# A change to a kernel

A Trainium2 kernel in raw Bass. Each change is traced through the code before it is run; then its result is given, and at the end why.

## The inputs

From the reference program:

~~~python
kernel_name = 'mk_gnn_preln_d2_gnn_r8_5fbe4b'
~~~

The reference program's inputs, by name, type and shape:

~~~text
x: float32 [1250, 512]
src: int32 [40000]
dst: int32 [40000]
edge_attr_512: float32 [40000, 512]
L0_gnn_Wm: float32 [512, 512]
L0_gnn_bm: float32 [512]
L0_gnn_Wu: float32 [512, 1024]
L0_gnn_bu: float32 [512]
L0_gnn_gamma: float32 [512]
L0_gnn_beta: float32 [512]
L1_gnn_W1: float32 [512, 1024]
L1_gnn_b1: float32 [1024]
L1_gnn_W2: float32 [1024, 512]
L1_gnn_b2: float32 [512]
L1_gnn_eps: float32 [1]
~~~

## The kernel

This version passes the check below. Parts that the changes do not touch are left out, as marked.

~~~python
from contextlib import ExitStack
import concourse.bass as bass
from concourse import mybir
F32 = mybir.dt.float32
F32R = mybir.dt.float32r
BF16 = mybir.dt.bfloat16
I32 = mybir.dt.int32
U16 = mybir.dt.uint16
ALU = mybir.AluOpType
ACT = mybir.ActivationFunctionType
AX = mybir.AxisListType
P = 128
SUB = 4
SLOTS = 4
HOTS = 3
SUM_HOTS = 3
TURNS = 2
W = 22
QUAD = 32
EPS = 1e-5
COUNT_MAX = 4096
PREP_SPANS = 4
PREP_KEYS = 11
PREP_OFFS = 15
PREP_ALL = 17
def gnn_kernel(nc, x, src, dst, edge, Wm, bm, Wu, bu, gamma, beta, W1, b1, W2, b2, eps, out):
    N, D = x.shape
    E = edge.shape[0]
    HID = W1.shape[1]
    NT = -(-N // P)
    NP = NT * P
    TAIL = N - (NT - 1) * P
    FC = D // P
    KC = HID // P
    GE = SUB * P
    NG = -(-E // GE)
    ETAIL = E - (NG - 1) * GE
    GP = NG + 1
    HB = NT
    KW = HB * W
    AW = NP + W
    SWD = NP + QUAD
    QS = [(0, 512), (512, 512), (1024, 256)]
    NQ = len(QS)
    WU_ORDER = list(range(FC, 2 * FC)) + list(range(FC))
    assert ETAIL % 2 == 0 and ETAIL <= GE // 2 and D == GE and FC == 4 and sum(n for _, n in QS) == NP
    assert len(QS) == 3 and QS[2][1] * 2 == 512 and KW <= 256 and NT == 10
    EAGER = 2
    COUNTED = [min(NG, (4 * (n + 1) + 2) // 3) for n in range(NG)]
    COUNTS = [list(range(COUNTED[n - 1] if n else 0, COUNTED[n])) for n in range(NG)]
    FULL = COUNTED.index(NG)
    H0_AT = list(range(2, 2 + NT))
    T_AT = [4, 5, 6, 10, 11, 15, 16, 20, 21, 25]
    U_AT = [7, 12, 17, 22, 27, 32, 37, 42, 47, 52]
    HH_AT = [FULL - 3 + b for b in range(NT)]
    ASIDE = {n: ("product", EAGER + n) for n in range(FC + 1 - EAGER)}
    ASIDE |= {T_AT[b]: ("transpose", b) for b in range(NT)} | {U_AT[b]: ("u1", b) for b in range(NT)}
    ASIDE_ORDER = [("product", k) for k in range(EAGER)] + [ASIDE[n] for n in sorted(ASIDE)]
    ASIDE_BANK = {what: 6 + n % 2 for n, what in enumerate(ASIDE_ORDER)}
    GEN_AT = 29
    SMALL_AT = 16
    assert len(ASIDE) == FC + 1 - EAGER + 2 * NT and U_AT[-1] + 2 < FULL and GEN_AT not in ASIDE and GEN_AT - 1 not in ASIDE
    EARLY = FULL + 1
    FOLD_AT = FULL + 1
    CONV_AT = FULL + 1
    PIECE_AT = FULL + 2
    DEG_AT = PIECE_AT + 6
    HAS_AT = DEG_AT + 1
    OUT_AT = PIECE_AT + NT
    PIECES = [(q, c) for q in range(NQ) for c in range(NT)]
    IN_LOOP = NG - PIECE_AT
    assert IN_LOOP <= 2 * NT and HAS_AT + NT <= NG and DEG_AT < OUT_AT
    DEG_BANK = 2
    CHUNK_BANK = [0, 1, 4, 5]
    at = [-(-nc.sbuf_base // 64) * 64]
    def place(name, shape, dt, offset=None):
        size = mybir.dt.size(dt)
        for n in shape[1:]:
            size *= n
        if offset is None:
            offset = at[0]
            at[0] += -(-size // 32) * 32
        return nc.alloc_sbuf_tensor_at(name, shape, dt, offset=offset), offset
    X, x_at = place("X", [P, NT, D], F32)
    Hl, _ = place("Hl", [P, NT, D], F32R, x_at)
    Hh, _ = place("Hh", [P, NT, D], F32R)
    U, u_at = place("U", [P, NT, D], F32)
    A16, a16_at = place("A16", [P, HB, AW], U16)
    aggT, agg_at = place("aggT", [P, FC, SWD], F32)
    Wu1T, w1_at = place("Wu1T", [P, FC, D], F32)
    CT, _ = place("CT", [P, FC, D], F32)
    W1s, _ = place("W1s", [P, FC, HID], F32, w1_at)
    W2s, _ = place("W2s", [P, KC, D], F32, a16_at)
    WuN, _ = place("WuN", [P, FC, 2 * D], F32, agg_at)
# ... lines 95 to 99 left out
    TB = 3
    xt = [place(f"xt{i}", [P, D], F32, w1_at + i * 2048)[0] for i in range(TB)]
    PAIRS = -(-NG // 2)
# ... lines 103 to 111 left out
    AR, _ = place("AR", [P, NT, NP], F32R, stream_at)
# ... lines 113 to 141 left out
    gammaB, _ = place("gammaB", [P, D], F32)
    buB, bu_at = place("buB", [P, D], F32)
    betaB, _ = place("betaB", [P, D], F32, bu_at)
    cbB, cb_at = place("cbB", [P, D], F32)
# ... lines 146 to 161 left out
    nunc, _ = place("nunc", [1, 2], I32)
    stats, _ = place("stats", [P, NT, 6], F32)
    mv, _ = place("mv", [P, NT, 2], F32)
    mv2, _ = place("mv2", [P, NT, 2], F32)
    ve, _ = place("ve", [P, NT], F32)
    ve2, _ = place("ve2", [P, NT], F32)
    rs, _ = place("rs", [P, NT], F32)
    rs2, _ = place("rs2", [P, NT], F32)
    rs0, _ = place("rs0", [P, NT], F32)
    nb0, _ = place("nb0", [P, NT], F32)
    nb, _ = place("nb", [P, NT], F32)
    degs, _ = place("degs", [P, NT], F32)
    rdeg, _ = place("rdeg", [P, NT], F32)
    has, _ = place("has", [P, NT], F32)
    assert at[0] <= nc.sbuf_usable_end, at[0] - nc.sbuf_usable_end
    ctx = ExitStack()
    with ctx:
        ps = ctx.enter_context(nc.psum_tensor("ps", [P, 8, 512], F32))
        def sem(name):
            return ctx.enter_context(nc.semaphore(name))
        add_step = sem("add_step")
        agg_done = sem("agg_done")
        banks_zero = sem("banks_zero")
        bm_in = sem("bm_in")
        bmB_done = sem("bmB_done")
        bu_in = sem("bu_in")
        c_mm = sem("c_mm")
        cb_done = sem("cb_done")
        centered = sem("centered")
        consts = sem("consts")
        conv = sem("conv")
        counts_done = sem("counts_done")
        deg_mm = sem("deg_mm")
        counts_zero = sem("counts_zero")
        ct_done = sem("ct_done")
        ct_mm = sem("ct_mm")
        deg_step = sem("deg_step")
        eps_ready = sem("eps_ready")
        extra_add = sem("extra_add")
        extra_conv = sem("extra_conv")
        extra_mm = sem("extra_mm")
        extra_ready = sem("extra_ready")
        fold_step = sem("fold_step")
        g_ready = sem("g_ready")
        gen_add = sem("gen_add")
        gen_ea_in = sem("gen_ea_in")
        gen_hot = sem("gen_hot")
        gen_mm = sem("gen_mm")
        gen_out = sem("gen_out")
        gen_prep = sem("gen_prep")
        gen_step = sem("gen_step")
# ... lines 213 to 233 left out
        late_in = sem("late_in")
        ln0 = sem("ln0")
        low0_ready = sem("low0_ready")
        most_ready = sem("most_ready")
# ... lines 238 to 264 left out
        blocks_turned = sem("blocks_turned")
        u1_done = sem("u1_done")
        u1_mm = sem("u1_mm")
        ve1_ready = sem("ve1_ready")
        ve2_ready = sem("ve2_ready")
        ve_ready = sem("ve_ready")
        w1_in = sem("w1_in")
        w2_in = sem("w2_in")
# ... lines 273 to 289 left out
        TP = ETAIL // 2
        GEN = NG * (1 + HB)
        @block.sync
        def _(sp):
# ... lines 294 to 299 left out
            for n in range(NG):
# ... lines 301 to 307 left out
                    sp.wait_ge(pads_set, 3)
                    sp.dma_start(X[:, 0:NT - 1, :], x[0:(NT - 1) * P, :].rearrange("(b p) d -> p b d", p=P)).then_inc(x_in, 16)
                    sp.dma_start(X[0:TAIL, NT - 1, :], x[(NT - 1) * P:N, :]).then_inc(x_in, 16)
                    sp.dma_start(bmC[:], bm.rearrange("(m p) -> p m", p=P), allow_slow_non_contiguous=True).then_inc(bm_in, 16)
                if n == SLOTS - 1:
                    sp.dma_start(buB[:], bu.rearrange("(a d) -> a d", a=1).broadcast_to([P, D])).then_inc(bu_in, 16)
                if n == SMALL_AT:
                    sp.dma_start(b1C[:], b1.rearrange("(k p) -> p k", p=P), allow_slow_non_contiguous=True).then_inc(small_in, 16)
                if n == SMALL_AT + 4:
                    sp.dma_start(epsC[:], eps.rearrange("(a d) -> a d", a=1).broadcast_to([P, 1])).then_inc(small_in, 16)
                if n == SMALL_AT + 8:
                    sp.dma_start(gammaB[:], gamma.rearrange("(a d) -> a d", a=1).broadcast_to([P, D])).then_inc(late_in, 16)
                if n == GEN_AT + 2:
                    sp.wait_ge(prep, PREP_ALL)
                    uncovered = sp.value_load(nunc[0:1, 0:1], min_val=0, max_val=2 * E)
                    with sp.If(uncovered > 0):
                        sp.wait_ge(gen_turned, 2)
                        with sp.Fori(0, NT) as b:
                            with sp.Fori(0, NG - 1) as g:
                                sp.wait_ge(gen_mm, b * GEN + g + 1)
                                sp.dma_start(genE[:].rearrange("p (h j) d -> p h j d", h=2),
                                             edge_g[bass.ds(g, 1)].rearrange("g p h j d -> (g p) h j d")).then_inc(gen_ea_in, 16)
                            sp.wait_ge(gen_mm, b * GEN + NG)
                            sp.dma_start(genE[0:TP, 0:2, :], edge_tail).then_inc(gen_ea_in, 16)
                        sp.nop()
            sp.wait_ge(u1_done, NT)
            sp.dma_start(betaB[:], beta.rearrange("(a d) -> a d", a=1).broadcast_to([P, D])).then_inc(late_in, 16)
            sp.wait_ge(deg_step, 3 + NT)
            sp.dma_start(b2B[:], b2.rearrange("(a d) -> a d", a=1).broadcast_to([P, D])).then_inc(late_in, 16)
            sp.wait_ge(most_ready, 2)
            def load_x(b):
                if b >= TB:
                    sp.wait_ge(x1_ready, b - TB + 1)
                rows = P if b < NT - 1 else TAIL
                sp.dma_start(xt[b % TB][0:rows, :], x[b * P:b * P + rows, :]).then_inc(xt_in[b % TB], 16)
            for b in range(NT):
                load_x(b)
            sp.wait_ge(x1_ready, NT)
            sp.wait_ge(c_mm, NT)
            sp.dma_start(W1s[:], W1.rearrange("(f p) h -> p f h", p=P)).then_inc(w1_in, 16)
            sp.wait_ge(conv, NT)
            sp.wait_ge(past_large, 1)
            sp.dma_start(W2s[:], W2.rearrange("(k p) d -> p k d", p=P)).then_inc(w2_in, 16)
            for b in range(NT):
                rows = P if b < NT - 1 else TAIL
                sp.wait_ge(y_done, b + 1)
                sp.dma_start(out[b * P:b * P + rows, :], U[0:rows, b, :]).then_inc(stored, 16)
            sp.wait_ge(stored, 16 * NT)
        @block.gpsimd
        def _(pool):
            nc.gpsimd.memset(dst_i[:], NP - 1).then_inc(pads_set, 1)
# ... lines 359 to 368 left out
            pool.wait_ge(consts, 3)
            pool.wait_ge(ve_ready, 1)
            nc.gpsimd.tensor_tensor(rs0[:], ve[:], mhalf[:], ALU.pow).then_inc(rs_ready, 1)
            def low_h0(b):
                pool.wait_ge(hi0_ready, b + 1)
                pool.wait_ge(hT_mm, b + 1)
                nc.gpsimd.tensor_tensor(Hl[:, b, :], X[:, b, :], Hh[:, b, :].bitcast(F32), ALU.subtract).then_inc(low0_ready, 1)
            def add_sums_of(n):
                _, loaded = nc.values_load_multi_w_load_instructions(
                    offrow[0:1, n * 4:n * 4 + 2].bitcast(I32), engines=(mybir.EngineType.Pool,), min_val=0, max_val=(NP << 16) - 1,
                    skip_runtime_bounds_check_because="a pair of least indices of nodes")
                for half, first in enumerate((loaded[0] & 0xFFFF, loaded[0] >> 16)):
                    first = nc.s_assert_within(first, 0, NP - 1, skip_runtime_bounds_check_because="each is the least of indices of nodes")
                    cols = aggT[:, :, bass.ds(first, W)]
                    if half == 0:
                        pool.wait_ge(turned_out, n + 1)
                    if n > 0 or half > 0:
                        pool.wait_ge(early_step, n * 2 + half)
                    sums = turned_sums[n % TURNS][:].rearrange("p (f q) -> p f q", f=FC)[:, :, half * QUAD:half * QUAD + W]
                    nc.gpsimd.tensor_tensor(cols, sums, cols, ALU.add).then_inc(early_step, 1)
# ... lines 389 to 399 left out
            for k in range(NT + 1):
                if k < NT:
                    pool.wait_ge(ve1_ready, k + 1)
                    nc.gpsimd.tensor_tensor(rs[:, k:k + 1], ve[:, k:k + 1], mhalf[:, 0:1], ALU.pow).then_inc(rs1_ready, 1)
                if k > 0:
                    b = k - 1
# ... lines 406 to 417 left out
        def _(act):
# ... lines 419 to 421 left out
            def wuT(n):
                k = WU_ORDER[n]
                act.wait_ge(wuT_mm, n + 1)
                nc.scalar.copy(Wu1T[:, k, :] if k < FC else Wu2T[:, k - FC, :], ps[:, 6 + n % 2, :]).then_inc(wuT_done, 1)
            def product_out(k):
                act.wait_ge(ct_mm, k + 1)
                nc.scalar.copy(CT[:, k, :], ps[:, ASIDE_BANK["product", k], :]).then_inc(ct_done, 1)
            def zero_counts(first, last):
                words = A16[:, first:last, :].bitcast(F32)
                nc.scalar.activation(words, iotaF[:, 0:1].rearrange("p (a b) -> p a b", a=1).broadcast_to(list(words.shape)), ACT.Copy,
                                     scale=0.0).then_inc(counts_zero, 1)
            act.wait_ge(consts, 1)
            zero_counts(0, HB // 2)
            for n in range(2 * FC):
                wuT(n)
            zero_counts(HB // 2, HB)
            def packed_copy(n):
                act.wait_ge(sums_done, n + 1)
                if n >= TURNS:
                    act.wait_ge(turned, n - TURNS + 1)
                nc.scalar.copy(packed_sums[n % TURNS][:], ps[:, n % 2, 0:D // 2]).then_inc(packed_out, 1)
            def turned_copy(n):
                act.wait_ge(turned, n + 1)
                if n >= TURNS:
                    act.wait_ge(early_step, (n - TURNS + 1) * 2)
                nc.scalar.copy(turned_sums[n % TURNS][:], ps[:, 2 + n % 2, 0:D // 2]).then_inc(turned_out, 1)
            def h0(b):
                if b == 0:
                    act.wait_ge(nb_ready, 1)
                nc.scalar.activation(X[:, b, :], X[:, b, :], ACT.Relu, bias=nb0[:, b:b + 1], scale=rs0[:, b:b + 1]).then_inc(h0_ready, 1)
            def transposed_h0(b):
                act.wait_ge(hT_mm, b + 1)
                nc.scalar.copy(U[:, b, :], ps[:, ASIDE_BANK["transpose", b], :]).then_inc(hT_done, 1)
            def high_h0(b):
                act.wait_ge(h0_ready, b + 1)
                nc.scalar.copy(Hh[:, b, :], X[:, b, :]).then_inc(hi0_ready, 1)
            def piece_conv(i):
                q, c = PIECES[i]
                if i == 0:
                    act.wait_ge(add_step, 2 * NG)
                if q == 1:
                    act.wait_ge(piece_mm, c + 1)
                if q == 2:
                    act.wait_ge(piece_mm, 2 * NT)
                start, cols = QS[q]
                nc.scalar.copy((ARd if q == 2 else ARc)[:, c, :], A16[:, c, start:start + cols]).then_inc(piece_ready, 1)
            product_out(0)
            act.wait_ge(prep, PREP_OFFS)
            act.dma_start(offrow[:].rearrange("a (g k) -> a g k", k=4), offs[0:NG, :]).then_inc(offs_in, 16)
            nc.scalar.activation(aggT[:], iotaF[:, 0:1].rearrange("p (a b) -> p a b", a=1).broadcast_to([P, FC, SWD]), ACT.Copy, scale=0.0).then_inc(sums_zero, 1)
            for k in range(1, EAGER):
                product_out(k)
            for n in range(NG):
                if n < EARLY:
                    packed_copy(n)
                if 0 < n <= EARLY:
                    turned_copy(n - 1)
                if n - 1 in ASIDE:
                    kind, k = ASIDE[n - 1]
                    if kind == "product" and k < FC:
                        product_out(k)
                    elif kind == "transpose":
                        transposed_h0(k)
                for b in range(NT):
                    if H0_AT[b] == n:
                        h0(b)
                    if HH_AT[b] == n:
                        high_h0(b)
                if CONV_AT <= n < CONV_AT + 2 * NT:
                    piece_conv(n - CONV_AT)
            act.wait_ge(small_in, 32)
            nc.scalar.activation(eps1[:], epsC[:], ACT.Copy, bias=1.0).then_inc(eps_ready, 1)
            act.wait_ge(eps_ready, 1)
            nc.scalar.activation(warm[:], onesF[:], ACT.Gelu).then_inc(eps_ready, 1)
            for i in range(NG - CONV_AT, len(PIECES)):
                piece_conv(i)
            act.wait_ge(most_ready, 2)
            large = act.value_load(most1[0:1, 0:1], min_val=0, max_val=E + P)
            act.wait_ge(sum_step, 2 * (NG - EARLY))
            act.wait_ge(piece_mm, 2 * NT)
            with act.If(large > COUNT_MAX):
                for c in range(NT):
                    ins = nc.scalar.copy(AR[:, c, :], A16[:, c, 0:NP])
                ins.then_inc(extra_conv, 1)
                act.wait_ge(extra_add, NQ)
            def full_conv(c):
                nc.scalar.copy(AR[:, c, :], A16[:, c, 0:NP]).then_inc(conv, 1)
            def h0_again(b):
                act.wait_ge(xt_in[b % TB], 16 * (b // TB + 1))
                if b >= TB:
                    act.wait_ge(o_sum, b - TB + 1)
                nc.scalar.activation(h0t[b % TB][:], xt[b % TB][:], ACT.Relu, bias=nb0[:, b:b + 1], scale=rs0[:, b:b + 1]).then_inc(h0t_ready, 1)
            def gelu(b):
                act.wait_ge(t_ready, b + 1)
                nc.scalar.activation(tt[b % TB][:], tt[b % TB][:], ACT.Gelu).then_inc(g_ready, 1)
            def h1(b):
                act.wait_ge(nb2_ready, b + 1)
                act.wait_ge(piece_mm, 2 * NT + b + 1)
                nc.scalar.activation(X[:, b, :], U[:, b, :], ACT.Relu, bias=nb[:, b:b + 1], scale=rs2[:, b:b + 1]).then_inc(h1_ready, 1)
            def h1_high(b):
                act.wait_ge(h1_ready, b + 1)
                nc.scalar.copy(Hh[:, b, :], X[:, b, :]).then_inc(hi1_ready, 1)
            def h1T(b):
                act.wait_ge(h1T_mm, b + 1)
                act.wait_ge(c_mm, b + 1)
                nc.scalar.activation(aggT[:, :, b * P:(b + 1) * P], ps[:, 6 + b % 2, :].rearrange("p (f n) -> p f n", f=FC),
                                     ACT.Copy, scale=eps1[:, 0:1]).then_inc(h1T_done, 1)
# ... lines 529 to 541 left out
            def hidden(start, cols, n):
                for k in range(KC):
                    act.wait_ge(hid_mm, n * KC + k + 1)
                    nc.scalar.activation(hid[:, k, bass.ds(start, cols)], ps[:, CHUNK_BANK[k % 4], 0:cols], ACT.Relu,
                                         bias=b1C[:, k:k + 1]).then_inc(hid_done, 1)
# ... lines 547 to 550 left out
        def _(dve):
            V = nc.vector
            count = [0]
            def step(ins):
                count[0] += 1
                ins.then_inc(prep, 1)
                dve.wait_ge(prep, count[0])
            V.memset(ps[:, 0:2, 0:256], 0.0).then_inc(banks_zero, 1)
            dve.wait_ge(consts, 2)
            V.tensor_scalar(ident[:], iotaF[:], pid[:, 0:1], None, ALU.is_equal).then_inc(ident_ready, 1)
            dve.wait_ge(idx_in, 64)
            G = slice(0, NG)
            def halves(t):
                return t[G, :].rearrange("g (h p) -> g h p", h=2)
            step(V.tensor_copy(dst_f[G, :], dst_i[G, :]))
            step(V.tensor_reduce(m4[G, 0:2], halves(dst_f), AX.X, ALU.min))
            step(V.tensor_tensor(halves(srel), halves(dst_f), m4[G, 0:2].rearrange("g (h a) -> g h a", a=1).broadcast_to([NG, 2, GE // 2]), ALU.subtract))
            step(V.tensor_scalar(hi_f[G, :].bitcast(I32), src_i[G, :], 7, None, ALU.logical_shift_right))
            assert count[0] == PREP_SPANS
            step(V.tensor_scalar(src_i[G, :], src_i[G, :], P - 1, None, ALU.bitwise_and))
            step(V.tensor_copy(hi_f[G, :], hi_f[G, :].bitcast(I32)))
            step(V.scalar_tensor_tensor(key[G, :], hi_f[G, :], float(W), srel[G, :], ALU.mult, ALU.add))
# ... lines 573 to 577 left out
            assert count[0] == PREP_KEYS
            step(V.tensor_scalar(valid[G, :], dst_f[G, :], float(N), None, ALU.is_lt))
            step(V.scalar_tensor_tensor(big[G, :], srel[G, :], float(W), valid[G, :], ALU.is_ge, ALU.mult))
            step(V.tensor_reduce(m4[G, 2:3], big[G, :], AX.X, ALU.add))
            step(V.tensor_copy(offs[G, 2:3], m4[G, 2:3]))
            assert count[0] == PREP_OFFS
            def index_table(q, name):
                dve.wait_ge(idxT_mm, q + 1)
                turned_table = ps[:, 2 + q, 0:SUB * GP].rearrange("p (j g) -> p j g", j=SUB)[:, :, 0:NG]
                if name == "srel":
                    V.tensor_copy(idxT[name][:, :, 0:NG], turned_table).then_inc(idxT_done, 1)
                else:
                    V.tensor_copy(pairT[name][:, 0:NG].rearrange("p g h j -> p (h j) g"), turned_table).then_inc(idxT_done, 1)
                dve.wait_ge(idxT_done, q + 1)
            def sums_hots(n):
                if n >= SUM_HOTS:
                    dve.wait_ge(sums_done, n - SUM_HOTS + 1)
                n1 = idxT["srel"][:, :, n:n + 1].broadcast_to([P, SUB, W])
                V.tensor_tensor(oneD[n % SUM_HOTS][:], iotaF[:, 0:W].rearrange("p (a n) -> p a n", a=1).broadcast_to([P, SUB, W]), n1,
                                ALU.is_equal).then_inc(hotD_ready, 1)
            def pair_hots(p, hot, width, name, ready):
                if p >= HOTS:
                    dve.wait_ge(counts_done, 2 * (p - HOTS + 1))
                groups = min(2, NG - 2 * p)
                halves_of = 2 * groups
                iota = iotaP[:, 0:width].rearrange("p (a c) j -> p a c j", a=1).broadcast_to([P, halves_of, width, 2])
                mine = pairT[name][:, 2 * p:2 * p + groups].rearrange("p g h (a j) -> p (g h) a j", a=1).broadcast_to([P, halves_of, width, 2])
                V.tensor_tensor(hot[p % HOTS][:, 0:groups].rearrange("p g h c j -> p (g h) c j"), iota, mine, ALU.is_equal).then_inc(ready, 1)
            def key_hots(p):
                pair_hots(p, oneK, KW, "key", hotK_ready)
            def source_hots(p):
                pair_hots(p, oneS, P, "lo", hotS_ready)
            def offsets(n):
                _, loaded = nc.values_load_multi_w_load_instructions(
                    offrow[0:1, n * 4:n * 4 + 2].bitcast(I32), engines=(mybir.EngineType.DVE,), min_val=0, max_val=(NP << 16) - 1,
                    skip_runtime_bounds_check_because="a pair of least indices of nodes")
                return [nc.s_assert_within(first, 0, NP - 1, skip_runtime_bounds_check_because="each is the least of indices of nodes")
                        for first in (loaded[0] & 0xFFFF, loaded[0] >> 16)]
            def add_counts(m, half, first):
                cols = A16[:, :, bass.ds(first, W)]
                if half == 0:
                    dve.wait_ge(counts_done, m + 1)
                if m > 0 or half > 0:
                    dve.wait_ge(add_step, m * 2 + half)
                V.tensor_tensor(cols, ps[:, 4 + m % 2, half * KW:(half + 1) * KW].rearrange("p (h w) -> p h w", w=W), cols, ALU.add).then_inc(add_step, 1)
            def turn_blocks(n):
                dve.wait_ge(sums_done, n + 1)
                if n < TURNS + EARLY:
                    dve.wait_ge(early_step, (n - TURNS + 1) * 2)
                else:
                    dve.wait_ge(sum_step, (n - TURNS + 1 - EARLY) * 2)
                V.transpose(turned_sums[n % TURNS][:], ps[:, n % 2, 0:D // 2]).then_inc(blocks_turned, 1)
            def add_sums_of(n, half, first):
                cols = aggT[:, :, bass.ds(first, W)]
                if half == 0:
                    dve.wait_ge(blocks_turned, n + 1 - EARLY)
                if n == EARLY and half == 0:
                    dve.wait_ge(early_step, 2 * EARLY)
                else:
                    dve.wait_ge(sum_step, (n - EARLY) * 2 + half)
                sums = turned_sums[n % TURNS][:].rearrange("p (h k w) -> p h k w", h=2, w=QUAD)[:, half, :, 0:W]
                V.tensor_tensor(cols, sums, cols, ALU.add).then_inc(sum_step, 1)
            def bias_out():
                dve.wait_ge(ct_mm, FC + 1)
                V.tensor_copy(cbB[:], ps[:, ASIDE_BANK["product", FC], :]).then_inc(cb_done, 1)
            def u1(b):
                if b == 0:
                    dve.wait_ge(bu_in, 16)
                dve.wait_ge(u1_mm, b + 1)
                V.tensor_tensor(U[:, b, :], ps[:, ASIDE_BANK["u1", b], :], buB[:], ALU.add).then_inc(u1_done, 1)
            def fold(c):
                if c > 1:
                    dve.wait_ge(fold_step, c - 1)
                here = A16[:, c, 0:NP]
                if c == 1:
                    dve.wait_ge(add_step, 2 * NG)
                    dve.wait_ge(u1_mm, NT)
                before = A16[:, 0, 0:NP] if c == 1 else acc[:]
                V.tensor_tensor(Dsum[:] if c == HB - 1 else acc[:], before, here, ALU.add).then_inc(fold_step, 1)
            def degrees():
                dve.wait_ge(deg_mm, 1)
                V.tensor_reduce(most1_f[0:1, 0:1], ps[0:1, DEG_BANK, 256:256 + P], AX.X, ALU.max).then_inc(most_ready, 1)
                dve.wait_ge(most_ready, 1)
                V.tensor_copy(most1[0:1, 0:1], most1_f[0:1, 0:1]).then_inc(most_ready, 1)
                V.tensor_scalar(degs[:], ps[:, DEG_BANK, 384:384 + NT], 1.0, None, ALU.max).then_inc(deg_step, 1)
                V.tensor_scalar(has[:], ps[:, DEG_BANK, 384:384 + NT], 1.0, None, ALU.min).then_inc(deg_step, 1)
                dve.wait_ge(deg_step, 2)
                V.reciprocal(rdeg[:], degs[:]).then_inc(deg_step, 1)
            def has_bias(b):
                if b == 0:
                    dve.wait_ge(deg_step, 3)
                    dve.wait_ge(u1_done, NT)
                    dve.wait_ge(cb_done, 1)
                V.scalar_tensor_tensor(U[:, b, :], cbB[:], has[:, b:b + 1], U[:, b, :], ALU.mult, ALU.add).then_inc(deg_step, 1)
            def piece_out(q, f):
                start, cols = QS[q]
                part = aggT[:, f, start:start + cols]
                V.tensor_tensor(part, ps[:, 4 + f, 0:cols], part, ALU.add).then_inc(agg_done, 1)
            index_table(0, "srel")
            for n in range(SUM_HOTS):
                sums_hots(n)
            dve.wait_ge(consts, 6)
            index_table(1, "key")
            key_hots(0)
            index_table(2, "lo")
            source_hots(0)
            for p in range(1, HOTS - 1):
                key_hots(p)
                source_hots(p)
            dve.wait_ge(x_in, 32)
            for b in range(NT):
                V.bn_stats(stats[:, b, :], X[:, b, :]).then_inc(ln0, 1)
            dve.wait_ge(ln0, NT)
            for b in range(NT):
                V.bn_aggr(mv[:, b, :], stats[:, b, :]).then_inc(ln0, 1)
            dve.wait_ge(ln0, 2 * NT)
            V.tensor_scalar(ve[:], mv[:, :, 1], EPS, None, ALU.add).then_inc(ve_ready, 1)
            dve.wait_ge(offs_in, 16)
            step(V.tensor_reduce(nunc_f[0:1, 0:1], offrow[:].rearrange("a (g k) -> a k g", k=4)[:, 2, :], AX.X, ALU.add))
            step(V.tensor_copy(nunc[0:1, 0:1], nunc_f[0:1, 0:1]))
            assert count[0] == PREP_ALL
            dve.wait_ge(counts_zero, 2)
            count_first, sum_first = offsets(0), None
            for n in range(NG):
                if n > EARLY:
                    turn_blocks(n - 1)
                    sum_first = offsets(n - 1)
                if n > 0 and n - 1 + SUM_HOTS < NG:
                    sums_hots(n - 1 + SUM_HOTS)
                for m in COUNTS[n]:
                    first = count_first
                    add_counts(m, 0, first[0])
                    ahead = m // 2 + HOTS - 1
                    if m % 2 == 0 and ahead < PAIRS:
                        key_hots(ahead)
                    elif ahead < PAIRS:
                        source_hots(ahead)
                    if m + 1 < NG:
                        count_first = offsets(m + 1)
                    add_counts(m, 1, first[1])
                if n == OUT_AT:
                    dve.wait_ge(piece_mm, NT)
                    dve.wait_ge(sum_step, (n - 1 - EARLY) * 2)
                    for f in range(FC):
                        piece_out(0, f)
                    dve.wait_ge(agg_done, FC)
                if n > EARLY:
                    for half in range(2):
                        add_sums_of(n - 1, half, sum_first[half])
                if n == 2:
                    dve.wait_ge(rs_ready, 1)
                    V.scalar_tensor_tensor(nb0[:], mv[:, :, 0], -1.0, rs0[:], ALU.mult, ALU.mult).then_inc(nb_ready, 1)
                if n - 1 in ASIDE:
                    kind, k = ASIDE[n - 1]
                    if kind == "product" and k == FC:
                        bias_out()
                if n - 2 in U_AT:
                    u1(U_AT.index(n - 2))
                for c in range(1, HB):
                    if FOLD_AT + (c - 1) // 2 == n:
                        fold(c)
                if n == FOLD_AT + HB // 2:
                    dve.wait_ge(fold_step, HB - 1)
                    V.tensor_reduce(most[:], Dsum[:], AX.X, ALU.max).then_inc(fold_step, 1)
                if n == DEG_AT:
                    degrees()
                if HAS_AT <= n < HAS_AT + NT:
                    has_bias(n - HAS_AT)
                if n == GEN_AT:
                    dve.wait_ge(add_step, COUNTED[n] * 2)
                    uncovered = dve.value_load(nunc[0:1, 0:1], min_val=0, max_val=2 * E)
                    with dve.If(uncovered > 0):
                        dve.wait_ge(early_step, n * 2)
                        V.tensor_scalar(valid[G, :], dst_f[G, :], 1.0, None, ALU.add).then_inc(gen_prep, 1)
                        V.memset(idxT["hit"][:], 0.0).then_inc(gen_out, 1)
                        dve.wait_ge(gen_prep, 1)
                        V.tensor_tensor(big[G, :], valid[G, :], big[G, :], ALU.mult).then_inc(gen_prep, 1)
                        dve.wait_ge(gen_prep, 2)
                        V.tensor_scalar(big[G, :], big[G, :], 1.0, None, ALU.subtract).then_inc(gen_prep, 1)
                        for q, name in enumerate(("hi", "dE")):
                            dve.wait_ge(gen_turned, q + 1)
                            turned_table = ps[:, 6 + q, 0:SUB * GP].rearrange("p (j g) -> p j g", j=SUB)[:, :, 0:NG]
                            V.tensor_copy(idxT[name][:, :, 0:NG], turned_table).then_inc(gen_out, 1)
                        dve.wait_ge(gen_out, 3)
                        V.tensor_copy(idxT["lo"][:, :, 0:NG], pairT["lo"][:, 0:NG].rearrange("p g h j -> p (h j) g")).then_inc(lo_ready, 1)
                        dve.wait_ge(lo_ready, 1)
                        with dve.Fori(0, NT) as b:
                            with dve.Fori(0, NG) as g:
                                dve.wait_ge(gen_mm, b * GEN + g + 1)
                                for j in range(SUB):
                                    last = V.tensor_scalar(genD[:, j, :], iotaF[:], idxT["dE"][:, j, bass.ds(g, 1)], None, ALU.is_equal)
                                last.then_inc(gen_hot, 1)
                                dve.wait_ge(gen_mm, b * GEN + g + 2)
# ... lines 771 to 773 left out
                            with dve.Fori(0, HB) as h:
                                V.tensor_scalar(idxT["hit"][:, :, 0:NG], idxT["hi"][:, :, 0:NG], 0.0, None, ALU.is_equal).then_inc(gen_step, 1)
                                with dve.Fori(0, NG) as g:
                                    dve.wait_ge(gen_step, b * (2 * HB + 2) + h * 2 + 1)
                                    dve.wait_ge(gen_mm, b * GEN + NG + h * NG + g + 1)
                                    for j in range(SUB):
                                        V.tensor_scalar(genS[:, j, :], iotaP[:, 0:P, 0], idxT["lo"][:, j, bass.ds(g, 1)], None, ALU.is_equal)
                                        last = V.tensor_scalar(genK[:, j, :], iotaP[:, 0:P, 0], idxT["dE"][:, j, bass.ds(g, 1)],
                                                               idxT["hit"][:, j, bass.ds(g, 1)], ALU.is_equal, ALU.mult)
# ... lines 783 to 786 left out
                                    dve.wait_ge(gen_add, b * GEN + NG + h * NG + g + 1)
                                V.tensor_scalar(idxT["hi"][:, :, 0:NG], idxT["hi"][:, :, 0:NG], -1.0, None, ALU.add).then_inc(gen_step, 1)
                                dve.wait_ge(gen_step, b * (2 * HB + 2) + h * 2 + 2)
                            V.tensor_scalar(idxT["hi"][:, :, 0:NG], idxT["hi"][:, :, 0:NG], float(HB), None, ALU.add).then_inc(gen_step, 1)
                            V.tensor_scalar(idxT["dE"][:, :, 0:NG], idxT["dE"][:, :, 0:NG], float(-P), None, ALU.add).then_inc(gen_step, 1)
                            dve.wait_ge(gen_step, (b + 1) * (2 * HB + 2))
                        V.nop()
# ... lines 794 to 818 left out
            with dve.If(large > COUNT_MAX):
                dve.wait_ge(extra_conv, 1)
                extra(0)
            def packed(first):
                return ps[:, first:first + 2, :].rearrange("p k (g n) -> p (k g) n", g=2)
            def add_sums(products, start):
                part = aggT[:, :, start:start + products.shape[-1]]
                return V.tensor_tensor(part, products, part, ALU.add)
            def update(b):
                dve.wait_ge(c_mm, b + 1)
                V.scalar_tensor_tensor(tt[b % TB][:], ps[:, 2 + b % 2, :], rdeg[:, b:b + 1], U[:, b, :], ALU.mult, ALU.add).then_inc(t_ready, 1)
            def add_h0(b):
                dve.wait_ge(g_ready, b + 1)
                dve.wait_ge(h0t_ready, b + 1)
                V.tensor_tensor(tt[b % TB][:], tt[b % TB][:], h0t[b % TB][:], ALU.add).then_inc(o_sum, 1)
            def o_moments(b):
                dve.wait_ge(o_sum, b + 1)
                V.bn_stats(stats[:, b, :], tt[b % TB][:]).then_inc(o_stats, 1)
            def o_moments2(b):
                dve.wait_ge(o_stats, b + 1)
                V.bn_aggr(mv[:, b, :], stats[:, b, :]).then_inc(o_aggr, 1)
            def o_variance(b):
                dve.wait_ge(o_aggr, b + 1)
                V.tensor_scalar(ve[:, b:b + 1], mv[:, b, 1:2], EPS, None, ALU.add).then_inc(ve1_ready, 1)
            def center(b):
                dve.wait_ge(o_aggr, b + 1)
                V.scalar_tensor_tensor(tt[b % TB][:], tt[b % TB][:], mv[:, b, 0:1], gammaB[:], ALU.subtract, ALU.mult).then_inc(centered, 1)
            def add_beta(b):
                dve.wait_ge(h0t_ready, b + 1)
                V.tensor_tensor(xt[b % TB][:], xt[b % TB][:], betaB[:], ALU.add).then_inc(xb_ready, 1)
            def add_x(b):
                dve.wait_ge(centered, b + 1)
                dve.wait_ge(rs1_ready, b + 1)
                dve.wait_ge(xb_ready, b + 1)
                V.scalar_tensor_tensor(U[:, b, :], tt[b % TB][:], rs[:, b:b + 1], xt[b % TB][:], ALU.mult, ALU.add).then_inc(x1_ready, 1)
            def x1_moments(b):
                dve.wait_ge(x1_ready, b + 1)
                V.bn_stats(stats[:, b, :], U[:, b, :]).then_inc(x1_stats, 1)
            def x1_moments2(b):
                dve.wait_ge(x1_stats, b + 1)
                V.bn_aggr(mv2[:, b, :], stats[:, b, :]).then_inc(x1_aggr, 1)
            def x1_variance(b):
                dve.wait_ge(x1_aggr, b + 1)
                V.tensor_scalar(ve2[:, b:b + 1], mv2[:, b, 1:2], EPS, None, ALU.add).then_inc(ve2_ready, 1)
            def shift(b):
                dve.wait_ge(rs2_ready, b + 1)
                V.scalar_tensor_tensor(nb[:, b:b + 1], mv2[:, b, 0:1], -1.0, rs2[:, b:b + 1], ALU.mult, ALU.mult).then_inc(nb2_ready, 1)
            def low_h1(b):
                dve.wait_ge(hi1_ready, b + 1)
                dve.wait_ge(h1T_mm, b + 1)
                V.tensor_tensor(Hl[:, b, :], X[:, b, :], Hh[:, b, :].bitcast(F32), ALU.subtract).then_inc(split1, 1)
            dve.wait_ge(late_in, 48)
            dve.wait_ge(deg_step, 3 + NT)
            STEPS = [(update, 0), (center, 2), (add_h0, 1), (add_x, 2), (o_moments, 1), (shift, 3), (x1_moments, 2), (add_beta, 1), (o_moments2, 1),
# ... lines 873 to 880 left out
            dve.wait_ge(h1T_done, NT)
            for n, (products, start) in enumerate(((None, 0), (packed(2), QS[1][0]), (packed(6), QS[1][0] + 256), (packed(2), QS[2][0]))):
                dve.wait_ge(rst_mm, n + 1)
                if n == 0:
# ... lines 885 to 900 left out
        def _(pe):
            T = nc.tensor
            pe.wait_ge(ident_ready, 1)
            def transpose_wu(n):
                k = WU_ORDER[n]
                for o in range(FC):
                    last = T.transpose(ps[:, 6 + n % 2, o * P:(o + 1) * P], WuN[:, o, k * P:(k + 1) * P], ident[:])
                last.then_inc(wuT_mm, 1)
# ... lines 909 to 911 left out
                if n == FC:
                    pe.wait_ge(wu1_in, 16)
                if n >= 2:
                    pe.wait_ge(wuT_done, n - 1)
                transpose_wu(n)
            def product(k):
                if k < 2:
                    pe.wait_ge(wuT_done, 2 * FC - 1 + k)
                if k == FC:
                    pe.wait_ge(bmB_done, 1)
                for m in range(FC):
                    last = T.matmul(ps[:, ASIDE_BANK["product", k], :], WmN[:, m, k * P:(k + 1) * P] if k < FC else bmB[:, m, :], Wu2T[:, m, :],
                                    start=m == 0, stop=m == FC - 1)
                last.then_inc(ct_mm, 1)
            def transpose_indices(mine, to, ready):
                for j in range(SUB):
                    cols = slice((j // 2) * (GE // 2) + j % 2, (j // 2 + 1) * (GE // 2), 2)
                    last = T.transpose(ps[:, to, j * GP:j * GP + NG], mine[0:NG, cols], ident[0:NG, 0:NG])
                last.then_inc(ready, 1)
            pe.wait_ge(wm_in, 16)
            product(0)
            pe.wait_ge(prep, PREP_KEYS)
            for q, mine in enumerate((srel, key, lo_f)):
                transpose_indices(mine, 2 + q, idxT_mm)
            for k in range(1, EAGER):
                product(k)
            pe.wait_ge(idxT_done, 3)
            pe.wait_ge(banks_zero, 1)
            def sums(n):
                s, h = n % SLOTS, n % SUM_HOTS
                pe.wait_ge(hotD_ready, n + 1)
                pe.wait_ge(ea_in[s], 16 * (n // SLOTS + 1))
                if 2 <= n < EARLY + 2:
                    pe.wait_ge(packed_out, n - 1)
                elif n >= 2:
                    pe.wait_ge(blocks_turned, n - 1 - EARLY)
                if n < EARLY:
                    for j in range(2):
                        for g in range(2):
                            for q in range(2):
                                rows = (q * 2 + g) * QUAD
                                data = ea[s][:, g * 2 + j, :].rearrange("p (c q d) -> p q c d", c=2, q=2)[:, q]
                                to = ps[rows:rows + W, n % 2, 0:256]
                                last = T.matmul(to.rearrange("p (c d) -> p c d", c=2), oneD[h][:, g * 2 + j, :], data,
                                                start=j == 0, stop=j == 1)
                else:
                    for g in range(2):
                        for j in range(2):
                            data = ea[s][:, g * 2 + j, :].rearrange("p (k q e) -> p q k e", k=FC, q=FC)
                            for q in range(FC):
                                to = ps[q * QUAD:q * QUAD + W, n % 2, g * P:(g + 1) * P]
# ... lines 963 to 965 left out
            def counts(m):
                sources, keys = [t[m // 2 % HOTS][:, m % 2] for t in (oneS, oneK)]
                pe.wait_ge(hotK_ready, m // 2 + 1)
                pe.wait_ge(hotS_ready, m // 2 + 1)
                if m >= 2:
                    pe.wait_ge(add_step, (m - 1) * 2)
                for j in range(SUB):
                    last = T.matmul(ps[:, 4 + m % 2, (j // 2) * KW:(j // 2 + 1) * KW], sources[:, j // 2, :, j % 2], keys[:, j // 2, :, j % 2],
                                    start=j % 2 == 0, stop=j % 2 == 1)
                last.then_inc(counts_done, 1)
            def turn(n):
                pe.wait_ge(packed_out, n + 1)
                if n >= 2:
                    pe.wait_ge(turned_out, n - 1)
                for c in range(2):
                    last = T.transpose(ps[:, 2 + n % 2, c * P:(c + 1) * P], packed_sums[n % TURNS][:, c * P:(c + 1) * P], ident[:])
                last.then_inc(turned, 1)
            def degree_products():
                pe.wait_ge(fold_step, HB)
                T.transpose(ps[0:1, DEG_BANK, 256:256 + P], most[:], ident[:])
                for d in range(NT):
                    last = T.matmul(ps[:, DEG_BANK, 384 + d:385 + d], Dsum[:, d * P:(d + 1) * P], onesF[:, 0:1], start=True, stop=True)
                last.then_inc(deg_mm, 1)
            def transpose_h0(b):
                pe.wait_ge(h0_ready, b + 1)
                for f in range(FC):
                    last = T.transpose(ps[:, ASIDE_BANK["transpose", b], f * P:(f + 1) * P], X[:, b, f * P:(f + 1) * P], ident[:])
                last.then_inc(hT_mm, 1)
            def u1(b, first):
                pe.wait_ge(hT_done, b + 1)
                for f in range(first, first + 2):
                    last = T.matmul(ps[:, ASIDE_BANK["u1", b], :], U[:, b, f * P:(f + 1) * P], Wu1T[:, f, :], start=f == 0, stop=f == FC - 1)
                if first == 2:
                    last.then_inc(u1_mm, 1)
            def bank_free(what):
                kind, k = what
                if kind == "product" and k < FC:
                    pe.wait_ge(ct_done, k + 1)
                elif kind == "product":
                    pe.wait_ge(cb_done, 1)
                elif kind == "transpose":
                    pe.wait_ge(hT_done, k + 1)
                else:
                    pe.wait_ge(u1_done, k + 1)
            def aside(kind, k):
                order = ASIDE_ORDER.index((kind, k))
                if order >= 2:
                    bank_free(ASIDE_ORDER[order - 2])
                if kind == "product":
                    product(k)
                elif kind == "transpose":
                    transpose_h0(k)
                else:
                    u1(k, 0)
            def bank(chunk, f, cols):
                if chunk == "A":
                    return ps[:, CHUNK_BANK[f], 0:cols]
                first = {"B": 2, "C": 6, "E": 2, "D": 0}[chunk]
                return ps[:, first + f // 2, (f % 2) * 256:(f % 2) * 256 + cols]
            NODES = {"A": QS[0], "D": QS[2], "E": QS[2], "B": (QS[1][0], 256), "C": (QS[1][0] + 256, 256)}
            def piece(i):
# ... lines 1027 to 1047 left out
            for n in range(NG):
                sums(n)
                if 0 < n <= EARLY:
                    turn(n - 1)
                if n == DEG_AT - 1:
                    degree_products()
                for m in COUNTS[n]:
                    counts(m)
                if n - 1 in U_AT:
                    u1(U_AT.index(n - 1), 2)
                if n in ASIDE:
                    aside(*ASIDE[n])
                if n == GEN_AT:
                    pe.wait_ge(prep, PREP_ALL)
                    uncovered = pe.value_load(nunc[0:1, 0:1], min_val=0, max_val=2 * E)
                    with pe.If(uncovered > 0):
                        for what in ASIDE_ORDER[:ASIDE_ORDER.index(ASIDE[max(k for k in ASIDE if k < GEN_AT)]) + 1][-2:]:
                            bank_free(what)
                        pe.wait_ge(gen_prep, 3)
# ... lines 1067 to 1107 left out
            def times_A(b, chunk):
                pe.wait_ge(split1, b + 1)
                pe.wait_ge(conv, b + 1)
                start, cols = NODES[chunk]
                for f in range(FC):
                    to, rows = bank(chunk, f, cols), slice(f * P, (f + 1) * P)
                    T.matmul(to, Hh[:, b, rows], AR[:, b, start:start + cols], start=b == 0 and (cols == 512 or f % 2 == 0), stop=False)
                    last = T.matmul(to, Hl[:, b, rows], AR[:, b, start:start + cols], start=False, stop=b == NT - 1 and (cols == 512 or f % 2 == 1))
                return last
            def transpose_h1(b):
                pe.wait_ge(h1_ready, b + 1)
                if b >= 2:
                    pe.wait_ge(h1T_done, b - 1)
                for f in range(FC):
                    last = T.transpose(ps[:, 6 + b % 2, f * P:(f + 1) * P], X[:, b, f * P:(f + 1) * P], ident[:])
                last.then_inc(h1T_mm, 1)
# ... lines 1124 to 1138 left out
            def late(count):
                for _ in range(count):
                    piece(late_pieces.pop(0))
# ... lines 1142 to 1179 left out
            def hidden(start, cols, n):
                for k in range(KC):
                    pe.wait_ge(hid_done, n * KC + k + 1)
                    for f in range(FC):
                        last = T.matmul(ps[:, CHUNK_BANK[k % 4], 0:cols], W1s[:, f, k * P:(k + 1) * P], aggT[:, f, bass.ds(start, cols)],
                                        start=f == 0, stop=f == FC - 1)
                    last.then_inc(hid_mm, 1)
# ... lines 1187 to 1199 left out
_INS = ['x', 'src', 'dst', 'edge_attr_512', 'L0_gnn_Wm', 'L0_gnn_bm', 'L0_gnn_Wu', 'L0_gnn_bu', 'L0_gnn_gamma',
        'L0_gnn_beta', 'L1_gnn_W1', 'L1_gnn_b1', 'L1_gnn_W2', 'L1_gnn_b2', 'L1_gnn_eps']
_OUTS = [((1250, 512), 'float32')]
def kernel(**inputs):
# ... lines 1204 to 1209 left out
    for name in _INS:
        a = _np.ascontiguousarray(inputs[name])
        arrays[f"in_{name}_dram"] = a
        args.append(nc.dram_tensor(f"in_{name}_dram", a.shape, _mybir.dt.from_np(a.dtype), kind="ExternalInput").ap())
    for i, (shape, dtype) in enumerate(_OUTS):
        dt = _mybir.dt.from_np(_np.dtype(dtype))
        args.append(nc.dram_tensor(f"out_{i}_dram", shape, dt, kind="ExternalOutput").ap())
# ... lines 1217 to 1220 left out
~~~

## The check

Each version is built for the chip and then run in the instruction-level simulator with its race detector on. The run must end, and the outputs must be finite and agree with the reference within bounds. A version can fail by a data race, a semaphore race, a deadlock, NaN or inf, wrong values, a read of memory that it has not written, or a refusal by the build. The simulator fills memory that was never written with NaN and refuses most reads of bytes that still belong to an earlier tile.

## Change 1, to the kernel above

~~~diff
--- before.py
+++ after.py
@@ -45,7 +45,8 @@
     WU_ORDER = list(range(FC, 2 * FC)) + list(range(FC))
     assert ETAIL % 2 == 0 and ETAIL <= GE // 2 and D == GE and FC == 4 and sum(n for _, n in QS) == NP
     assert len(QS) == 3 and QS[2][1] * 2 == 512 and KW <= 256 and NT == 10
-    EAGER = 2
+    EAGER = FC - 1
+    MOMENTS = [4, 7, NT]
     COUNTED = [min(NG, (4 * (n + 1) + 2) // 3) for n in range(NG)]
     COUNTS = [list(range(COUNTED[n - 1] if n else 0, COUNTED[n])) for n in range(NG)]
     FULL = COUNTED.index(NG)
@@ -66,6 +67,7 @@
     PIECE_AT = FULL + 2
     DEG_AT = PIECE_AT + 6
     HAS_AT = DEG_AT + 1
+    BIAS_AT = DEG_AT - 1
     OUT_AT = PIECE_AT + NT
     PIECES = [(q, c) for q in range(NQ) for c in range(NT)]
     IN_LOOP = NG - PIECE_AT
@@ -184,6 +186,7 @@
         banks_zero = sem("banks_zero")
         bm_in = sem("bm_in")
         bmB_done = sem("bmB_done")
+        bu_added = sem("bu_added")
         bu_in = sem("bu_in")
         c_mm = sem("c_mm")
         cb_done = sem("cb_done")
@@ -330,7 +333,7 @@
                             sp.wait_ge(gen_mm, b * GEN + NG)
                             sp.dma_start(genE[0:TP, 0:2, :], edge_tail).then_inc(gen_ea_in, 16)
                         sp.nop()
-            sp.wait_ge(u1_done, NT)
+            sp.wait_ge(bu_added, NT)
             sp.dma_start(betaB[:], beta.rearrange("(a d) -> a d", a=1).broadcast_to([P, D])).then_inc(late_in, 16)
             sp.wait_ge(deg_step, 3 + NT)
             sp.dma_start(b2B[:], b2.rearrange("(a d) -> a d", a=1).broadcast_to([P, D])).then_inc(late_in, 16)
@@ -452,6 +455,9 @@
             def transposed_h0(b):
                 act.wait_ge(hT_mm, b + 1)
                 nc.scalar.copy(U[:, b, :], ps[:, ASIDE_BANK["transpose", b], :]).then_inc(hT_done, 1)
+            def u1_out(b):
+                act.wait_ge(u1_mm, b + 1)
+                nc.scalar.copy(U[:, b, :], ps[:, ASIDE_BANK["u1", b], :]).then_inc(u1_done, 1)
             def high_h0(b):
                 act.wait_ge(h0_ready, b + 1)
                 nc.scalar.copy(Hh[:, b, :], X[:, b, :]).then_inc(hi0_ready, 1)
@@ -482,6 +488,8 @@
                         product_out(k)
                     elif kind == "transpose":
                         transposed_h0(k)
+                if n - 2 in U_AT:
+                    u1_out(U_AT.index(n - 2))
                 for b in range(NT):
                     if H0_AT[b] == n:
                         h0(b)
@@ -640,11 +648,11 @@
             def bias_out():
                 dve.wait_ge(ct_mm, FC + 1)
                 V.tensor_copy(cbB[:], ps[:, ASIDE_BANK["product", FC], :]).then_inc(cb_done, 1)
-            def u1(b):
+            def add_bias(b):
                 if b == 0:
                     dve.wait_ge(bu_in, 16)
-                dve.wait_ge(u1_mm, b + 1)
-                V.tensor_tensor(U[:, b, :], ps[:, ASIDE_BANK["u1", b], :], buB[:], ALU.add).then_inc(u1_done, 1)
+                    dve.wait_ge(u1_done, NT)
+                V.tensor_tensor(U[:, b, :], U[:, b, :], buB[:], ALU.add).then_inc(bu_added, 1)
             def fold(c):
                 if c > 1:
                     dve.wait_ge(fold_step, c - 1)
@@ -666,8 +674,8 @@
             def has_bias(b):
                 if b == 0:
                     dve.wait_ge(deg_step, 3)
-                    dve.wait_ge(u1_done, NT)
                     dve.wait_ge(cb_done, 1)
+                dve.wait_ge(bu_added, b + 1)
                 V.scalar_tensor_tensor(U[:, b, :], cbB[:], has[:, b:b + 1], U[:, b, :], ALU.mult, ALU.add).then_inc(deg_step, 1)
             def piece_out(q, f):
                 start, cols = QS[q]
@@ -684,14 +692,17 @@
             for p in range(1, HOTS - 1):
                 key_hots(p)
                 source_hots(p)
+            def x_moments(first, last):
+                for b in range(first, last):
+                    V.bn_stats(stats[:, b, :], X[:, b, :]).then_inc(ln0, 1)
+            def x_variances():
+                dve.wait_ge(ln0, NT)
+                for b in range(NT):
+                    V.bn_aggr(mv[:, b, :], stats[:, b, :]).then_inc(ln0, 1)
+                dve.wait_ge(ln0, 2 * NT)
+                V.tensor_scalar(ve[:], mv[:, :, 1], EPS, None, ALU.add).then_inc(ve_ready, 1)
             dve.wait_ge(x_in, 32)
-            for b in range(NT):
-                V.bn_stats(stats[:, b, :], X[:, b, :]).then_inc(ln0, 1)
-            dve.wait_ge(ln0, NT)
-            for b in range(NT):
-                V.bn_aggr(mv[:, b, :], stats[:, b, :]).then_inc(ln0, 1)
-            dve.wait_ge(ln0, 2 * NT)
-            V.tensor_scalar(ve[:], mv[:, :, 1], EPS, None, ALU.add).then_inc(ve_ready, 1)
+            x_moments(0, MOMENTS[0])
             dve.wait_ge(offs_in, 16)
             step(V.tensor_reduce(nunc_f[0:1, 0:1], offrow[:].rearrange("a (g k) -> a k g", k=4)[:, 2, :], AX.X, ALU.add))
             step(V.tensor_copy(nunc[0:1, 0:1], nunc_f[0:1, 0:1]))
@@ -724,6 +735,10 @@
                 if n > EARLY:
                     for half in range(2):
                         add_sums_of(n - 1, half, sum_first[half])
+                if n < 2:
+                    x_moments(MOMENTS[n], MOMENTS[n + 1])
+                if n == 1:
+                    x_variances()
                 if n == 2:
                     dve.wait_ge(rs_ready, 1)
                     V.scalar_tensor_tensor(nb0[:], mv[:, :, 0], -1.0, rs0[:], ALU.mult, ALU.mult).then_inc(nb_ready, 1)
@@ -731,8 +746,6 @@
                     kind, k = ASIDE[n - 1]
                     if kind == "product" and k == FC:
                         bias_out()
-                if n - 2 in U_AT:
-                    u1(U_AT.index(n - 2))
                 for c in range(1, HB):
                     if FOLD_AT + (c - 1) // 2 == n:
                         fold(c)
@@ -741,6 +754,8 @@
                     V.tensor_reduce(most[:], Dsum[:], AX.X, ALU.max).then_inc(fold_step, 1)
                 if n == DEG_AT:
                     degrees()
+                if BIAS_AT <= n < BIAS_AT + NT:
+                    add_bias(n - BIAS_AT)
                 if HAS_AT <= n < HAS_AT + NT:
                     has_bias(n - HAS_AT)
                 if n == GEN_AT:
~~~

### Trace

1. Hunks, in order:
- Constants: `EAGER` goes from 2 to `FC - 1` = 3, and `MOMENTS = [4, 7, NT]` is new. `ASIDE`, `ASIDE_ORDER`, `ASIDE_BANK` (PSUM banks 6 and 7) and the eager loops on PE and ACT depend on `EAGER`.
- `BIAS_AT = DEG_AT - 1` is new.
- Semaphore `bu_added` is new.
- sync: the `betaB` load waits on `bu_added` instead of `u1_done`.
- ACT: `u1_out(b)` copies bank to `U[:, b, :]` and increments `u1_done`; it is called at `n - 2 in U_AT`.
- DVE: `u1(b)` becomes `add_bias(b)`, in place on `U` with `buB`.
- DVE: `has_bias` drops the `u1_done` wait and waits on `bu_added`.
- DVE: `bn_stats` is split into 4, 3 and 3 blocks; `bn_aggr` and `ve` move to loop trip n == 1.
- DVE: the `u1` call goes; the `add_bias` call comes at `BIAS_AT`.

2. Tables after the constant. `ASIDE = {n: ("product", EAGER + n) for n in range(FC + 1 - EAGER)}` gives {0: product 3, 1: product 4}. `ASIDE_ORDER` is still products 0, 1, 2, 3, 4, then transposes and u1 in trip order. `ASIDE_BANK` is 6, 7, 6, 7, 6 for products 0 to 4. The assert `len(ASIDE) == FC + 1 - EAGER + 2 * NT` reads 22 == 22, since T_AT starts at 4 and U_AT at 7. GEN_AT 29 and 28 stay out of `ASIDE`. The build asserts hold.

3. Eager products on PE. `product(0)` writes bank 6 after `wuT_done` >= 7. Then come `pe.wait_ge(prep, PREP_KEYS)`, three `transpose_indices` into banks 2, 3, 4, and `for k in range(1, EAGER): product(k)`. The loop now runs k = 1 (bank 7) and k = 2 (bank 6 again). Before, it ran k = 1 only, so each eager product had its own bank.

4. Question: what holds product 2 off bank 6 until product 0 has been copied out? Within `product(k)` the waits are `if k < 2: pe.wait_ge(wuT_done, 2 * FC - 1 + k)` and `if k == FC: pe.wait_ge(bmB_done, 1)`. For k = 2 neither applies. The bank guard, `bank_free(ASIDE_ORDER[order - 2])`, sits in `aside`, which the eager loop does not call. So no wait on `ct_done` >= 1 stands there.

5. The reader of that bank: ACT's `product_out(0)` does `act.wait_ge(ct_mm, k + 1)` and `nc.scalar.copy(CT[:, k, :], ps[:, ASIDE_BANK["product", k], :]).then_inc(ct_done, 1)`, reading bank 6. It increments `ct_done` to 1. The PE waits on `ct_done` only in `bank_free`, first at trip n = 0 for product 3, which frees product 1 with `ct_done` >= 2. That is after product 2 has been issued.

6. Could another chain order them? PE's `wuT_done` >= 8 in `product(1)` is met by ACT's `wuT(7)`, which precedes `zero_counts(HB // 2, HB)` and `product_out(0)` in ACT's stream, so it proves nothing about the copy. `prep` >= 11 comes from DVE steps; the printed ones there wait on `consts`, `idx_in` and `prep`, none of which follows the copy. ACT itself reaches the `offs` DMA only after the copy, but that feeds `offs_in`, which DVE waits on much later. Lines 573 to 577 are left out, but the count there only runs from 7 to 11. `pe.wait_ge(idxT_done, 3)` and `banks_zero` come after product 2. No printed edge orders the copy before the write.

7. Effect. Product 2 starts with `start=m == 0`, overwriting all 512 columns of bank 6 on 128 partitions, which is the same bank × quadrants the ACT copy reads. The Trainium skill's PSUM page says a TensorE write and a ScalarE read on one bank × quadrant at once collide, the hardware does not arbitrate, and the guard must be a semaphore by bank. If the copy is late, CT block 0 takes product 2's values. DVE's prep may in practice delay PE long enough, yet that is timing, not an order.

8. Remaining eager code. ACT's `for k in range(1, EAGER): product_out(k)` copies products 1 and 2 after `ct_mm` >= 2 and 3. Product 3 at n = 0 waits `ct_done` >= 2; product 4 at n = 1 waits `ct_done` >= 3. The first transpose at n = 4 waits `ct_done` >= 4, and ACT copies product 3 at its trip 1. The next order waits `cb_done`, which `bias_out` raises at DVE trip 2. Only product 2's reuse is unguarded.

9. `u1_out`. PE does the first half at n = 7 and the second at 8 with `u1_mm`; ACT copies at 9 after `u1_mm` >= 1. It overwrites `U[:, 0, :]`, which the matmuls read as weights; `u1_mm` sits on the last matmul, and matmuls complete in program order, so this closes. The bank guard still waits `u1_done`, now from ACT. At n = 29 (GEN) `bank_free` for u1 4 needs `u1_done` >= 5, raised at ACT trip 29 (27 + 2); ACT gets there from PE's `sums(29)` and `turn(28)`, both before GEN. No cycle.

10. `add_bias`. Both inputs and the output are SBUF F32 at partition 0. b == 0 waits `u1_done` >= 10. The last `u1_out` is at trip 54, while `BIAS_AT` = FULL + 7 with FULL > 54. `has_bias(b)` runs two trips later, with `bu_added` >= b + 1 covering its read of `U`. `bu_added` has a single incrementing queue.

11. `betaB` shares bytes with `buB`; `sp.wait_ge(bu_added, NT)` lets its load start after all ten reads. The sync wait moves later, but the next wait, `deg_step` >= 13, was later still.

12. Moments. The blocks run 0..3 before the loop, 4..6 at n = 0, 7..9 at n = 1, then `x_variances` waits `ln0` >= 10 and 20. `ve_ready` frees Pool's `rs0`; `nb0` at n = 2 waits `rs_ready`. Pool now reaches its early sums later, but DVE in trips 0 and 1 waits on `sums_done` and `counts_done` only: PE's `sums(0)`, `sums(1)` and `counts(2)` need `packed_out`, `ct_done` and `bmB_done`, with no need of Pool's sums on the printed lines. `h0` writes X after `nb_ready`, which follows all `bn_stats` reads. Closed.

13. Weighing: the moments and bias moves are ordered. The unguarded second use of bank 6 by `product(2)` against ACT's `product_out(0)` exists on every schedule as an unordered pair and comes at the start of the kernel. A race detector should report it before any value is compared. Forecast: a data race on PSUM bank 6.

Verdict before the run: it fails with a data race (chance of passing: 5 in 100).

### Result

The version failed with a data race.

~~~text
PsumBankConflict: PSUM bank conflict (core 0): Activation READ(ps) and the earlier PE WRITE(ps) both use PSUM bank 6, partitions 0-31, and nothing orders them: the earlier instruction is PE instruction #53 and engine Activation is only synchronized with PE instructions through #36.
Prior Instruction I-5794 :  PE Matmult out=[dt.float32@ps_set+3072:[[4096, 128], [1, 512]]] in=[dt.float32@Wu2T_60_set:[[2048, 128], [1, 512]], dt.float32@WmN_61_set+256:[[2048, 128], [1, 128]]] start_tensor_calc=True stop_tensor_calc=False tile_size=(128, 128) tile_position=(0, 0) 
Current Instruction I-1745 : ACT TensorCopy wait:S[ct_mm]>=1 out=[dt.float32@CT_56_set:[[2048, 128], [1, 512]]] in=[dt.float32@ps_set+3072:[[4096, 128], [1, 512]]]  update:S[ct_done]++1
~~~

## Trying a fix

Steps 3 to 6 found this fault. The message's prior PE Matmult, instruction #53, reads `Wu2T` and `WmN+256`, so it is product 2. The Activation read of bank 6 is `product_out(0)`, ordered only through PE #36. Product 2 must wait for `ct_done` >= 1 before reusing the bank.

~~~diff
--- before.py
+++ after.py
@@ -950,4 +950,6 @@
                 transpose_indices(mine, 2 + q, idxT_mm)
             for k in range(1, EAGER):
+                if k >= 2:
+                    pe.wait_ge(ct_done, k - 1)
                 product(k)
             pe.wait_ge(idxT_done, 3)
~~~

The wait puts product 2's first write after the copy of product 0. It cannot close a cycle on the printed lines: ACT reaches `product_out(0)` needing only `ct_mm` >= 1, which product 0 raises before the wait. `ct_done` is incremented by ACT alone, in order, and later `bank_free` counts are unchanged. The remaining risk is a second fault in the moved moments or in the moved bias, perhaps against left-out code; the printed waits order both. Chance of passing: 88 in 100.

The patched version passed the check.

The run shows that the reported race is gone and that the wait closes no cycle on the check's inputs; the patched version was not run on a chip. The wait asks for no more than the copy of product 0, which the reuse of bank 6 needs; since PE issues in order, the work behind product 2 waits with it. The forecast's "needing only `ct_mm` >= 1" is too narrow: before `product_out(0)`, ACT also waits for `consts` >= 1 and, in `wuT(n)`, for `wuT_mm` up to 8. Lines 419 to 421, in ACT's block before the copy, are left out, so for them the absence of a cycle rests on the run.

## Why change 1 failed

The deciding rule, from the Trainium skill's PSUM page, is that two engines on one bank × quadrant must be ordered by a semaphore. Before the change product 2 was issued through `aside`, whose `bank_free` made PE wait for product 0's copy. On a chip an overlap raises `PSUM_COLLISION` and spoils reads, and a late copy would take product 2's values; harm is possible there, not run.

The trace in hindsight. The forecast was right, and steps 3 to 7 decided it.

Step 12 is false in its lists of waits. On the printed lines `bmB_done` is waited for only in `product(FC)`, which PE issues at trip 1 after `counts(2)`, so `sums(0)`, `sums(1)` and `counts(2)` do not need it; `counts(2)` does wait for `add_step` >= 2, which the step leaves out. DVE in trips 0 and 1 also waits on its own `add_step` and `ln0`, not on `sums_done` and `counts_done` only. The step's conclusion, that none of this needs Pool's sums, holds on the printed lines.

Step 6 could not see the left-out lines 573 to 577; the message settles that nothing there orders the pair. The patched version's pass settles the doubts about the moved bias and moments for the simulator, on the check's inputs.

To carry over. When a constant lengthens a loop whose outputs rotate through PSUM banks, check that each write to a repeated bank is ordered after the copy out of its earlier contents, especially where the reuse guard lives in another caller.
